# A change to a kernel

A Trainium2 kernel in raw Bass. Each change is traced through the code before it is run; then its result is given, and at the end why.

## The inputs

From the reference program:

~~~python
kernel_name = 'mk_conv_seq_d2_conv_nchw96_d1e003'
~~~

The reference program's inputs, by name, type and shape:

~~~text
x: float32 [16, 96, 64, 64]
L0_conv_fc1_w: float32 [96, 96]
L0_conv_fc1_b: float32 [96]
L0_conv_fc1_s: float32 [96]
L0_conv_fc1_t: float32 [96]
L0_conv_ew: float32 [192, 192]
L0_conv_eb: float32 [192]
L0_conv_es: float32 [192]
L0_conv_et: float32 [192]
L0_conv_fc2_w: float32 [96, 192]
L0_conv_fc2_b: float32 [96]
L0_conv_fc2_s: float32 [96]
L0_conv_fc2_t: float32 [96]
L1_conv_w1: float32 [576, 96]
L1_conv_g1: float32 [576]
L1_conv_b1: float32 [576]
L1_conv_m1: float32 [576]
L1_conv_v1: float32 [576]
L1_conv_wd: float32 [576, 1, 3, 3]
L1_conv_gd: float32 [576]
L1_conv_bd: float32 [576]
L1_conv_md: float32 [576]
L1_conv_vd: float32 [576]
L1_conv_w2: float32 [96, 576]
L1_conv_g2: float32 [96]
L1_conv_b2: float32 [96]
L1_conv_m2: float32 [96]
L1_conv_v2: float32 [96]
~~~

## The kernel

This version passes the check below. Parts that the changes do not touch are left out, as marked.

~~~python
import concourse.bass as bass
from concourse import mybir
from contextlib import ExitStack
B, C, H, W = 16, 96, 64, 64
WS = 8
NODES = WS * WS
O = 2 * C
KN = 8
HID = 576
FULL, HALF = HID // 128, HID % 128
PAIRS = (H // WS) * (W // WS) // 2
CHUNKS = H // WS
PPC = PAIRS // CHUNKS
CW = WS * W
STRIP = 16
STRIPS = H // STRIP
SLOTS = PAIRS // STRIPS
TAPS = 9
MISC = 3
PADW = W + 2
ONE128 = 128
NPAIRS, NSTRIPS = B * PAIRS, B * STRIPS
def valid(v, n):
    return not isinstance(v, int) or 0 <= v < n
FC1_AT = {5: (0, 7), 6: (1, 0), 13: (1, 1), 14: (1, 2), 21: (1, 3), 22: (1, 4), 29: (1, 5), 30: (1, 6)}
SSQ_AT = {2: (0, 5), 3: (0, 6), 6: (0, 7), 10: (1, 0), 18: (1, 1), 19: (1, 2), 22: (1, 3), 26: (1, 4)}
FC1_FIRST = {16: (1, 0), 17: (1, 1), 19: (1, 2), 20: (1, 3), 22: (1, 4), 29: (1, 5), 30: (1, 6)}
SSQ_FIRST = {17: (1, 0), 18: (1, 1), 20: (1, 2), 22: (1, 3), 26: (1, 4)}
NORMS_AT = 7
INV_AT = {8: 0}
ROWS_AT = 9
XN_AT = {11: 0, 12: 1, 13: 2, 14: 3}
# ... lines 33 to 36 left out
RELU2_AT = {6: [0], 7: [1], 10: [2], 11: [3, 4]}
W2_AT = {12: 0, 14: 1, 15: 2, 16: 3}
TAP_COUNTS = [5, 4, 5, 5, 5, 5, 6, 5]
ORDER = ('ssq', 'fc1', 'inv', 'fc2', 'w1', 'w2')
ADD_AT = {o + 1: q for o, q in W2_AT.items() if q % 2 == 1}
STORE_AT = {o + 2: q for o, q in W2_AT.items() if q % 2 == 1}
FIRST = [(g, k) for k in range(1, TAPS) for g in (0, 1)]
SECOND = [(g, k) for k in range(1, TAPS) for g in (2, 3, 4)]
TAP_AT = {2 + n: (FIRST + SECOND)[sum(TAP_COUNTS[:n]):sum(TAP_COUNTS[:n + 1])]
          for n in range(SLOTS)}
def w1_slot(gr, m):
    return next(o for o, parts in W1_AT.items() if (gr, m) in parts)
def due_in(table, b, p):
    found = []
    for o in sorted(table, reverse=True):
        if (p - o) % SLOTS == 0:
            k = (p - o) // SLOTS - 2
            if valid(STRIPS * b + k, NSTRIPS):
                found.append((o, k % STRIPS, STRIPS * b + k, table[o]))
    return found
def misc_jobs(b, p):
    jobs = []
    half = p // 16
    bi = b + half
# ... lines 61 to 63 left out
    for kind, table in (("ssq", SSQ_FIRST if first else SSQ_AT), ("fc1", FC1_FIRST if first else FC1_AT)):
# ... lines 65 to 67 left out
                jobs.append((kind, b + ahead, c))
    if q in INV_AT and valid(bi, B):
        jobs.append(("inv", bi, c0 + INV_AT[q]))
    if p % 4 == 1:
        bc, c = (b, (p - 5) // 4) if p >= 5 else (b - 1, CHUNKS - 1)
        if valid(bc, B):
            jobs.append(("fc2", bc, c))
# ... lines 75 to 78 left out
    jobs.sort(key=lambda job: ORDER.index(job[0]))
    return jobs
PART_STARTS = (0.25, 0.5, 0.75)
def part_of(jobs, part):
    return [k for k in range(len(jobs)) if sum(k >= f * len(jobs) for f in PART_STARTS) == part]
def jobs_in(b, upto=PAIRS):
    return sum(len(misc_jobs(b, p)) for p in range(16 if b < 0 else 0, upto))
PER_IMAGE = jobs_in(1)
BEFORE = {-1: 0, 0: jobs_in(-1)}
# ... lines 88 to 91 left out
def jobs_before(b):
    return BEFORE[b] if isinstance(b, int) else BEFORE[1] + (b - 1) * PER_IMAGE
def job_at(b, p, kind, which):
    n = 0
    for pp in range(16 if isinstance(b, int) and b < 0 else 0, PAIRS):
        for j in misc_jobs(b, pp):
            n += 1
            if pp == p and j[0] == kind and j[-1] == which:
                return jobs_before(b) + n
    raise AssertionError((b, p, kind, which))
def bank_of(b, p, k):
    if not isinstance(b, int):
        b = 1
    return (jobs_in(b, p) + k) % MISC
def bank_free(b, p, k):
    if not isinstance(b, int):
        b = 1
    i = jobs_in(b, p) + k
    if i >= MISC:
        return MISC
    backs = []
    for n in [] if b < 0 else [jobs_in(0), jobs_in(1)] if b == 1 else [jobs_in(b - 1)]:
        backs += [i + n - j for j in range(n) if j % MISC == i % MISC][-1:]
    return min(backs, default=i + 1)
def when(b, p, ago):
    p -= ago
    return (b, p) if p >= 0 else (b - 1, p + PAIRS)
def tap_number(s, g, k):
    k -= 1
    return s * 5 * (TAPS - 1) + (2 * k + g if g < 2 else 2 * (TAPS - 1) + 3 * k + g - 2) + 1
def due(count):
    return not isinstance(count, int) or count > 0
def build(nc, x, p97, p128, rows97, consts, consts128, consts16, out):
    f32, f16, u32 = mybir.dt.float32, mybir.dt.float16, mybir.dt.uint32
    ALU, ACT, AX = mybir.AluOpType, mybir.ActivationFunctionType, mybir.AxisListType
    ctx = ExitStack()
    with ctx:
        def sb(name, shape, dt=f32):
            return ctx.enter_context(nc.sbuf_tensor(name, shape, dt))
        def pb(name, shape):
            return ctx.enter_context(nc.psum_tensor(name, shape, f32))
        def sem(name):
            return ctx.enter_context(nc.semaphore(name))
        w97 = sb("w97", [C + 1, P97])
        w128 = sb("w128", [128, P128])
        cst = sb("cst", [128, CF])
        ones = sb("ones", [C, 1])
        eye128 = sb("eye128", [128, 128])
        c16 = sb("c16", [128, C16], f16)
        wVU = sb("wVU", [C + 1, 2, O])
        l0sc = sb("l0sc", [C, 2])
        bn = sb("bn", [128, 3, 5])
        sc1, sh1 = sb("sc1", [128, 5]), sb("sh1", [128, 5])
# ... lines 145 to 149 left out
        def col97(k):
            return w97[0:C, k:k + 1]
# ... lines 152 to 162 left out
        eye = cst[:, 81:81 + NODES]
        I2 = c16[:, 0:NODES]
        Imask = c16[:, 64:128]
        negI = c16[:, 192:256]
        LK = c16[:, 256:256 + KN * 128].rearrange("p (k m) -> p k m", k=KN)
# ... lines 168 to 172 left out
        ssq = sb("ssq", [128, 4 * PPC])
# ... lines 174 to 177 left out
        rows_dram = nc.dram_tensor("rows_dram", [2, 4 * CW], f32, kind="Internal").ap()
# ... lines 179 to 181 left out
        feat = sb("feat", [128, 2, 128], f16)
        featT = sb("featT", [128, 2, NODES], f16)
        VU = sb("VU", [128, 2, 2, O])
        MV = sb("MV", [128, 2, 2, (KN + 1) * NODES])
        g = sb("g", [128, 2, 3, NODES, KN + 1])
        gflat = g[:, 0].rearrange("p c n k -> p (c n k)")
        c16f = gflat[:, 0:C16]
        r97 = g[0:C + 1, 1].rearrange("p c n k -> p (c n k)")[:, 0:3 * O]
        hid = sb("hid", [128, 2, PPC, 3, NODES])
# ... lines 191 to 193 left out
        res = sb("res", [C, 2, CW])
        pmisc = [pb(f"pmisc{k}", [128, 512]) for k in range(MISC)]
        pscore = pb("pscore", [128, 512])
        pself = pb("pself", [128, 512])
        pvu = pb("pvu", [128, 512])
        pone = pvu[:, :].rearrange("p (k n) -> p k n", k=KN)
        pg = [pb(f"pg{k}", [128, 512]) for k in range(2)]
# ... lines 201 to 207 left out
        misc_ready, misc_evac = sem("misc_ready"), sem("misc_evac")
# ... lines 209 to 211 left out
        score_ready, top8_ready, idx_ready, a_ready, feat_ready = (sem(n) for n in (
            "score_ready", "top8_ready", "idx_ready", "a_ready", "feat_ready"))
        featT_ready, featT_evac, onehot_in, onehot_ready = (sem(n) for n in (
            "featT_ready", "featT_evac", "onehot_in", "onehot_ready"))
        vu_ready, vu_evac, gather_ready, self_ready, gelu_done, self_gelu = (sem(n) for n in (
            "vu_ready", "vu_evac", "gather_ready", "self_ready", "gelu_done", "self_gelu"))
        sp_passed, pool_passed, dve_passed = sem("sp_passed"), sem("pool_passed"), sem("dve_passed")
        hid_ready, tap0_done, tap_done, relu_done = (sem(n) for n in (
            "hid_ready", "tap0_done", "tap_done", "relu_done"))
        block = ctx.enter_context(nc.Block())
        def image_loop(eng, image, tail):
            image(-1, 16, PAIRS)
            image(0, 0, PAIRS)
            with eng.Fori(1, B - 2, 2) as b:
                image(b, 0, PAIRS)
                image(b + 1, 0, PAIRS)
            image(B - 1, 0, PAIRS)
            image(B, 0, tail)
        @block.sync
        def _(sp):
            xv = x.rearrange("b c row col -> b c (row col)")
            ov = out.rearrange("b c row col -> b c (row col)")
            def load_half(b, h):
                sp.dma_start(xin[:, h, :], xv[b, :, h * 4 * CW:(h + 1) * 4 * CW]).then_inc(xin_load[h], 16)
            sp.dma_start(w97[:, :], p97).then_inc(w97_load, 16)
            load_half(0, 0)
            sp.dma_start(w128[:, :], p128).then_inc(param_load, 16)
            sp.dma_start(r97[:, :], rows97).then_inc(param_load, 16)
            sp.dma_start(cst[:, :], consts).then_inc(param_load, 16)
            sp.dma_start(eye128[:, :], consts128).then_inc(param_load, 16)
            sp.dma_start(c16f[:, :], consts16).then_inc(param_load, 16)
            load_half(0, 1)
            def broadcast_norms(b, p, bi, h):
                n = 2 * bi + h
                fb, fp = when(b, p, ROWS_AT - 8)
                sp.wait_ge(misc_evac, job_at(fb, fp, "inv", 4 * h))
                sp.sem_inc(sp_passed, 1)
                sp.dma_start(rows_dram.rearrange("k (r n) -> (k r) n", n=128), norm_rows[:, :]).then_inc(rows_stored, 16)
                sp.wait_ge(rows_stored, 16 * (n + 1))
                sp.sem_inc(sp_passed, 1)
                if due(count := 4 * n):
                    sp.wait_ge(xn_ready, count)
                sp.sem_inc(sp_passed, 1)
                rows = invb[:, :, :].rearrange("p c n -> p (c n)")
                sp.dma_start(rows[0:C, :], rows_dram[0:1, :].to_broadcast([C, 4 * CW])).then_inc(rows_loaded, 16)
                sp.dma_start(rows[C:C + 1, :], rows_dram[1:2, :]).then_inc(rows_loaded, 16)
            def image(b, p0, p1):
                for p in range(p0, p1):
                    h = 1 if p < 16 else 0
                    if p % 16 == ROWS_AT and valid(b if h else b + 1, B):
                        broadcast_norms(b, p, b if h else b + 1, h)
                    if p in (1, 8) and valid(b, B) and valid(b + 1, B):
                        h = p // 8
                        if due(count := CHUNKS * b + 4 * h + 4):
                            sp.wait_ge(ysq_ready, count)
                        sp.sem_inc(sp_passed, 1)
                        load_half(b + 1, h)
                    for o, t, s, q in due_in(STORE_AT, b, p):
                        sp.wait_ge(out_sum[q // 2], 16 * (s + 1))
                        sp.sem_inc(sp_passed, 1)
                        c = 2 * t + q // 2
                        bs = b if p - o >= 2 * SLOTS else b - 1
                        sp.dma_start(ov[bs, :, c * CW:(c + 1) * CW], res[:, q // 2, :]).then_inc(
                            store_done[q // 2], 16)
            image_loop(sp, image, TAIL)
            for k in range(2):
                sp.wait_ge(store_done[k], 16 * NSTRIPS)
        @block.gpsimd
        def _(pool):
            pool.wait_ge(consts_ready, 2)
            xv = x.rearrange("b c row col -> b c (row col)")
            x1v = x1[:, :, :].rearrange("c row col -> c (row col)")
            def add_input(b, p, bc, c):
                pool.wait_ge(misc_evac, job_at(b, p, "fc2", c))
                pool.sem_inc(pool_passed, 1)
                nc.gpsimd.dma_start(x1v[:, c * CW:(c + 1) * CW], xv[bc, :, c * CW:(c + 1) * CW],
                                    accum_op=ALU.add).then_inc(x1_sum[c % 4], 16)
            def add_x1(b, p, o, t, s, q):
                fb, fp = when(b, p, 1)
                pool.wait_ge(misc_evac, job_at(fb, fp, "w2", q))
                pool.sem_inc(pool_passed, 1)
                c = 2 * t + q // 2
                nc.gpsimd.dma_start(res[:, q // 2, :], x1v[:, c * CW:(c + 1) * CW],
                                    accum_op=ALU.add).then_inc(out_sum[q // 2], 16)
            def inverse_norms(b, p, bi, h):
                n = 2 * bi + h
                fb, fp = when(b, p, 1)
                if due(count := job_at(fb, fp, "ssq", 4 * h + 3)):
                    pool.wait_ge(misc_evac, count)
                if due(count := 32 * n):
                    pool.wait_ge(rows_loaded, count)
                pool.sem_inc(pool_passed, 1)
                inv = norms[:, 0, :]
                nc.gpsimd.tensor_scalar(clamped[:, :], ssq[:, :], 1e-24, None, ALU.max).then_inc(pool_step, 1)
                pool.wait_ge(pool_step, 4 * n + 1)
                nc.gpsimd.tensor_tensor(inv, clamped[:, :], expo[:, 0:1].to_broadcast([128, 4 * PPC]),
                                        ALU.pow).then_inc(pool_step, 1)
                pool.wait_ge(pool_step, 4 * n + 2)
                nc.gpsimd.tensor_tensor(sqn[:, 0, :], ssq[:, :], inv, ALU.mult).then_inc(pool_step, 1)
                pool.wait_ge(pool_step, 4 * n + 3)
                nc.gpsimd.tensor_tensor(sqn[:, 1, :], sqn[:, 0, :], inv, ALU.mult).then_inc(pool_step, 1)
                pool.wait_ge(pool_step, 4 * n + 4)
                pool.sem_inc(pool_passed, 1)
                nc.gpsimd.tensor_scalar(norms[:, 1, :], sqn[:, 1, :], -0.5, None, ALU.mult).then_inc(inv_ready, 1)
            def stationary_copy(bi, c):
                pool.wait_ge(xn_ready, CHUNKS * bi + c + 1)
                if due(count := PPC * (CHUNKS * bi + c - 3)):
                    pool.wait_ge(score_ready, count)
                pool.sem_inc(pool_passed, 1)
                nc.gpsimd.tensor_copy(xs[0:C, c % 4, :], xn[0:C, c % 4, :]).then_inc(xs_ready, 1)
            def image(b, p0, p1):
                for p in range(p0, p1):
                    h = 1 if p < 16 else 0
                    bi = b if h else b + 1
                    if p % 16 == NORMS_AT and valid(bi, B):
                        inverse_norms(b, p, bi, h)
                    for o, t, s, q in due_in(ADD_AT, b, p):
                        add_x1(b, p, o, t, s, q)
                    if p % 16 in XN_AT and valid(bi, B):
                        stationary_copy(bi, 4 * h + XN_AT[p % 16])
                    if p % 4 == 1:
                        bc, c = (b, (p - 5) // 4) if p >= 5 else (b - 1, CHUNKS - 1)
                        if valid(bc, B):
                            add_input(b, p, bc, c)
            image_loop(pool, image, TAIL)
        @block.tensor
        def _(pe):
            def shared_job(b, p, k, job):
# ... lines 340 to 351 left out
                elif kind == "ssq":
                    bi, c = job[1:]
                    if due(count := CHUNKS * bi + c + 1):
                        pe.wait_ge(ysq_ready, count)
                    for j in range(PPC):
                        last = nc.tensor.matmul(ps[:, j:j + 1], ysq[:, c % 2, j * 128:(j + 1) * 128], ones[:, :],
                                                start=True, stop=True)
                elif kind == "inv":
                    bi, c = job[1:]
                    pe.wait_ge(inv_ready, 2 * bi + c // 4 + 1)
                    last = nc.tensor.matmul(ps[0:8 * PPC, 0:128], norms[:, :, :].rearrange("p k j -> p (k j)"),
                                            eye128[:, :], start=True, stop=True)
                elif kind == "fc2":
                    bc, c = job[1:]
                    if due(count := PAIRS * bc + PPC * (c + 1)):
                        pe.wait_ge(hid_ready, count)
                    hc = hid[:, c % 2]
                    pw = ps[0:C, :].rearrange("p (q win n) -> p q win n", q=PPC, win=2)
                    for w in range(2):
                        nc.tensor.matmul(pw[:, :, w, :], fc2T[:, 1 + w, :], hc[:, :, 2, :], start=(w == 0),
                                         stop=False)
                    last = nc.tensor.matmul(ps[0:C, :].rearrange("p (q n) -> p q n", q=PPC), fc2T[:, 0, :],
                                            hc[:, :, 0:2, :].rearrange("p q win n -> p q (win n)"), start=False,
                                            stop=True)
                elif kind == "w1":
                    t, s, (gr, m) = job[1:]
                    if gr == 0 and m == 0:
                        for c in range(2 * t + 1 if t else 0, min(2 * t + 2, CHUNKS - 1) + 1):
                            pe.wait_ge(x1_sum[c % 4], 8 * (s - t) + 16 * (c // 4 + 1))
                    top = STRIP * t - 1
                    if gr < FULL:
# ... lines 383 to 407 left out
            def pair(p):
                p %= PAIRS
                return p // PPC, (p % PPC) * 128
            def scores(b, P, p):
                c, o = pair(p)
                if o == 0:
                    if due(count := CHUNKS * b + p // PPC + 1):
                        pe.wait_ge(xs_ready, count)
                if due(count := P):
                    pe.wait_ge(idx_ready, count)
                S = pscore[:, 0:NODES]
                for w in range(2):
                    at = slice(o + 64 * w, o + 64 * w + 64)
                    nc.tensor.matmul(S[64 * w:64 * w + 64, :], xs[:, c % 4, at], xn[:, c % 4, at], start=True, stop=False)
                for w in range(2):
                    last = nc.tensor.matmul(S[64 * w:64 * w + 64, :], Imask, negI, start=False, stop=True)
                last.then_inc(score_ready, 1)
            def feature_transpose(P, p):
                if due(count := P + 1):
                    pe.wait_ge(feat_ready, count)
                if due(count := P - 2):
                    pe.wait_ge(self_gelu, count)
                if due(count := P):
                    pe.wait_ge(featT_evac, count)
                nc.tensor.matmul(pself[:, 256:320], feat[:, p % 2, :], I2,
                                 start=True, stop=True).then_inc(featT_ready, 1)
            def expand(P, p):
                if due(count := P + 1):
                    pe.wait_ge(featT_evac, count)
                if due(count := P):
                    pe.wait_ge(vu_evac, count)
                for k in range(KN):
                    last = nc.tensor.matmul(pone[:, k, :], LK[:, k, :], featT[:, p % 2, :], start=True, stop=True)
                last.then_inc(onehot_in, 1)
            def values(P, p):
                c, o = pair(p)
                if due(count := P + 1):
                    pe.wait_ge(onehot_ready, count)
                for w in range(2):
                    nodes = y[:, c, o + NODES * w:o + NODES * (w + 1)]
                    for k in range(2):
                        h = 64 * (w ^ k)
                        last = nc.tensor.matmul(pvu[h:h + 64, O * w:O * (w + 1)], nodes, wVU[:, k, :], start=True,
                                                stop=True)
                last.then_inc(vu_ready, 1)
            def gather(P, p, part):
                n = 3 * P + part
                if due(count := n - 1):
                    pe.wait_ge(gelu_done, count)
                ps = pg[(3 * p + part) % 2]
                r = p % 2
                cols = [MV[:, r, w, 0:KN * NODES] for w in range(2)]
                if part < 2:
                    last = nc.tensor.matmul(ps[:, :], VU[:, r, part, 0:ONE128], cols[part], start=True, stop=True)
                else:
                    for w in range(2):
                        last = nc.tensor.matmul(ps[64 * w:64 * w + 64, :], VU[:, r, w, ONE128:O], cols[w],
                                                start=True, stop=True)
                last.then_inc(gather_ready, 1)
            def self_full(P, p):
                r = p % 2
                if due(count := P):
                    pe.wait_ge(self_gelu, count)
                pe.wait_ge(featT_evac, P + 3 if not isinstance(P, int) else min(P + 3, NPAIRS))
                for w in range(2):
                    nc.tensor.matmul(pself[:, 64 * w:64 * w + 64], VU[:, r, w, 0:ONE128], MV[:, r, w, KN * NODES:],
                                     start=True, stop=True)
            def self_half(P, p):
                r = p % 2
                for w in range(2):
                    last = nc.tensor.matmul(pself[64 * w:64 * w + 64, 128:192], VU[:, r, w, ONE128:O],
                                            MV[:, r, w, KN * NODES:], start=True, stop=True)
                last.then_inc(self_ready, 1)
            pe.wait_ge(consts_ready, 1)
            def image(b, p0, p1):
                for p in range(p0, p1):
                    P = PAIRS * b + p
                    if isinstance(b, int) and b == -1 and p == 16 + NORMS_AT:
                        pe.wait_ge(consts_ready, 2)
                    jobs = misc_jobs(b, p)
                    if valid(P + 3, NPAIRS):
                        scores(b, P + 3, p + 3)
                    if valid(P, NPAIRS):
                        if due(count := P + 1):
                            pe.wait_ge(onehot_ready, count)
                        if due(count := P + 1):
                            pe.wait_ge(vu_evac, count)
                        gather(P, p, 0)
                    if valid(P + 2, NPAIRS):
                        feature_transpose(P + 2, p + 2)
                    for k in part_of(jobs, 0):
                        shared_job(b, p, k, jobs[k])
                    if valid(P + 1, NPAIRS):
                        expand(P + 1, p + 1)
                    if valid(P, NPAIRS):
                        gather(P, p, 1)
                    for k in part_of(jobs, 1):
                        shared_job(b, p, k, jobs[k])
                    for k in part_of(jobs, 2) + part_of(jobs, 3):
                        shared_job(b, p, k, jobs[k])
                    if valid(P, NPAIRS):
                        self_full(P, p)
                    if valid(P + 1, NPAIRS):
                        values(P + 1, p + 1)
                    if valid(P, NPAIRS):
                        gather(P, p, 2)
                    if valid(P, NPAIRS):
                        self_half(P, p)
            image_loop(pe, image, TAIL)
        @block.scalar
        def _(act):
            def shared_evac(b, p, k, job):
                n = jobs_before(b) + jobs_in(b if isinstance(b, int) else 1, p) + k
                ps = pmisc[bank_of(b, p, k)]
                kind = job[0]
                act.wait_ge(misc_ready, n + 1)
                if kind == "fc1":
                    bi, c = job[1:]
                    if due(count := PAIRS * (bi - 1) + PPC * (c + 1)):
                        act.wait_ge(vu_ready, count)
                    if due(count := CHUNKS * (bi - 1) + c + 1):
                        act.wait_ge(xn_ready, count)
# ... lines 530 to 535 left out
                elif kind == "ssq":
                    bi, c = job[1:]
                    if c % 4 == 0:
                        if due(count := 2 * bi + c // 4):
                            act.wait_ge(inv_ready, count)
                    nc.scalar.activation(ssq[:, (c % 4) * PPC:(c % 4 + 1) * PPC], ps[:, 0:PPC],
                                         ACT.Copy).then_inc(misc_evac, 1)
                elif kind == "inv":
                    bi, c = job[1:]
                    if due(count := 16 * (2 * bi + c // 4)):
                        act.wait_ge(rows_stored, count)
                    nc.scalar.activation(norm_rows[:, :], ps[0:8 * PPC, 0:128], ACT.Copy).then_inc(misc_evac, 1)
                elif kind == "fc2":
                    bc, c = job[1:]
                    src = ps[0:C, :].rearrange("p (win row col) -> p win row col", win=WS, row=WS)
                    dst = x1[:, c * WS:(c + 1) * WS, :].rearrange("p row (win col) -> p win row col", win=WS)
                    nc.scalar.activation(dst, src, ACT.Identity, bias=l0sc[:, 1:2]).then_inc(misc_evac, 1)
                elif kind == "w1":
                    t, s, (gr, m) = job[1:]
                    if m == 0:
                        if due(count := tap_number(s - 1, gr, TAPS - 1)):
                            act.wait_ge(tap_done, count)
                    sc, sh = sc1[:, gr:gr + 1], sh1[:, gr:gr + 1]
                    if gr < FULL:
# ... lines 560 to 570 left out
                    else:
# ... lines 572 to 576 left out
                        else:
# ... lines 578 to 580 left out
                            for u in range(2):
# ... lines 582 to 586 left out
                                last = nc.scalar.activation(
                                    hpad[h:h + 64, gr, r0:r1, 1:W + 1],
                                    ps[h:h + 64, o:o + (r1 - r0) * W].rearrange("p (row col) -> p row col", col=W),
                                    ACT.Relu, bias=sh[h:h + 64, :], scale=sc[h:h + 64, :])
                            last.then_inc(misc_evac, 1)
                else:
                    t, s, q = job[1:]
                    cc = q // 2
                    if q % 2 == 0:
                        if due(count := 16 * s):
                            act.wait_ge(store_done[cc], count)
                    nc.scalar.activation(res[:, cc, (q % 2) * 4 * W:(q % 2 + 1) * 4 * W], ps[0:C, 0:4 * W],
                                         ACT.Identity, bias=sc2[:, 1:2]).then_inc(misc_evac, 1)
            def featT_copy(P, p):
                act.wait_ge(featT_ready, P + 1)
                if due(count := P - 1):
                    act.wait_ge(onehot_in, count)
                nc.scalar.activation(featT[:, p % 2, :], pself[:, 256:320], ACT.Copy).then_inc(featT_evac, 1)
            def feature_square(P, p):
                act.wait_ge(a_ready, P + 1)
                nc.scalar.activation(feat[:, p % 2, 2 * KN:4 * KN], feat[:, p % 2, 0:2 * KN], ACT.Square).then_inc(feat_ready, 1)
            def onehot(P, p):
                act.wait_ge(onehot_in, P + 1)
                if due(count := P - 1):
                    act.wait_ge(self_ready, count)
                for w in range(2):
                    h = 64 * w
                    last = nc.scalar.activation(MV[h:h + 64, p % 2, w, 0:KN * NODES].rearrange("p (n k) -> p n k", k=KN),
                                                pone[h:h + 64, :, :].rearrange("p k n -> p n k"), ACT.Relu,
                                                bias=nbias[h:h + 64, :], scale=1.0)
                last.then_inc(onehot_ready, 1)
            def vu_copy(P, p):
                act.wait_ge(vu_ready, P + 1)
                r = p % 2
                nc.scalar.activation(VU[:, r, :, :], pvu[:, 0:2 * O].rearrange("p (win o) -> p win o", win=2),
                                     ACT.Copy).then_inc(vu_evac, 1)
            def gelu(P, p, part):
                act.wait_ge(gather_ready, 3 * P + part + 1)
                if part == 0:
                    if due(count := P - 1):
                        act.wait_ge(hid_ready, count)
                nc.scalar.activation(g[:, p % 2, part, :, 0:KN],
                                     pg[(3 * p + part) % 2][:, :].rearrange("p (n k) -> p n k", k=KN),
                                     ACT.Gelu).then_inc(gelu_done, 1)
            def gelu_self(P, p):
                act.wait_ge(self_ready, P + 1)
                nc.scalar.activation(g[:, p % 2, :, :, KN],
                                     pself[:, 0:192].rearrange("p (c n) -> p c n", c=3),
                                     ACT.Gelu).then_inc(self_gelu, 1)
            def tap0(b, p, o, t, gr):
                m = 2 if gr < FULL else 1
                fb, fp = when(b, p, o - w1_slot(gr, m))
                act.wait_ge(misc_evac, job_at(fb, fp, "w1", (gr, m)))
                rows = STRIP if gr < FULL else STRIP // 2
                nc.scalar.activation(acc[:, t % 2, gr, 0:rows * W].rearrange("p (row col) -> p row col", col=W),
                                     hpad[:, gr, 0:rows, 0:W], ACT.Copy, scale=wd[:, gr, 0:1]).then_inc(tap0_done, 1)
            def relu2(s, par, gr):
                if due(count := tap_number(s, gr, TAPS - 1)):
                    act.wait_ge(tap_done, count)
                n = STRIP * W if gr < FULL else STRIP * W // 2
                nc.scalar.activation(acc[:, par, gr, 0:n], acc[:, par, gr, 0:n], ACT.Relu,
                                     bias=shd[:, gr:gr + 1], scale=scd[:, gr:gr + 1]).then_inc(relu_done, 1)
# ... lines 649 to 653 left out
            def image(b, p0, p1):
                for p in range(p0, p1):
                    P = PAIRS * b + p
                    if isinstance(b, int) and b == -1 and p == 16 + NORMS_AT:
                        act.wait_ge(consts_ready, 2)
                    jobs = misc_jobs(b, p)
                    h = 1 if p < 16 else 0
                    bi = b if h else b + 1
                    if valid(P, NPAIRS):
                        gelu(P, p, 0)
                    if valid(P + 2, NPAIRS):
                        featT_copy(P + 2, p + 2)
                    for k in part_of(jobs, 0):
                        shared_evac(b, p, k, jobs[k])
                    for o, t, s, groups in due_in(TAP0_AT, b, p):
                        for gr in groups:
                            tap0(b, p, o, t, gr)
                    if valid(P + 1, NPAIRS):
                        onehot(P + 1, p + 1)
                    if valid(P, NPAIRS):
                        gelu(P, p, 1)
                    for k in part_of(jobs, 1):
                        shared_evac(b, p, k, jobs[k])
                    for k in part_of(jobs, 2) + part_of(jobs, 3):
                        shared_evac(b, p, k, jobs[k])
                    if valid(P + 1, NPAIRS):
                        vu_copy(P + 1, p + 1)
                    if valid(P + 3, NPAIRS):
                        feature_square(P + 3, p + 3)
                    if valid(P, NPAIRS):
                        gelu(P, p, 2)
                        gelu_self(P, p)
                    for o, t, s, groups in due_in(TAP0_LATE, b, p):
                        for gr in groups:
                            tap0(b, p, o, t, gr)
                    for _, t, s, groups in due_in(RELU2_AT, b, p):
                        for gr in groups:
                            relu2(s, t % 2, gr)
            image_loop(act, image, TAIL)
        @block.vector
        def _(dve):
            steps = [0]
            def step(ins):
                steps[0] += 1
                ins.then_inc(dve_setup, 1)
                dve.wait_ge(dve_setup, steps[0])
# ... lines 700 to 711 left out
            nc.vector.memset(expo[:, :], -0.5)
            dve.wait_ge(param_load, 80)
            EPS = 1e-5
            nc.vector.tensor_scalar(bn[:, 0, :], bnp[:, 3, :], EPS, None, ALU.add).then_inc(bn_sqrt_in, 1)
            nc.vector.tensor_scalar(bn[:, 1, :], bnp[:, 7, :], EPS, None, ALU.add).then_inc(bn_sqrt_in, 1)
            nc.vector.tensor_scalar(tmp2[:, 0:1], col97(V97 + 9), EPS, None, ALU.add).then_inc(bn_sqrt_in, 1)
            nc.vector.tensor_scalar(v2_row, v2_row, EPS, None, ALU.add).then_inc(bn_sqrt_in, 1)
            step(nc.vector.tensor_copy(c16[:, :], c16f[:, :]))
            for r in range(2):
                for w in range(2):
                    v, u = 64 * w, 64 * (1 - w)
                    nc.vector.tensor_copy(MV[v:v + 64, r, w, KN * NODES:], eye[v:v + 64, :])
                    nc.vector.tensor_copy(MV[u:u + 64, r, w, KN * NODES:], eye[u:u + 64, :])
                    step(nc.vector.tensor_copy(MV[u:u + 64, r, w, 0:KN * NODES].rearrange("p (n k) -> p n k", k=KN),
                                               eye[u:u + 64, :].unsqueeze(2).to_broadcast([64, NODES, KN])))
            es = r97[:, 0:O]
            step(nc.vector.tensor_tensor(wVU[:, 1, :], r97[:, O:2 * O], r97[:, 2 * O:3 * O], ALU.subtract))
            step(nc.vector.tensor_tensor(wVU[:, 1, :], wVU[:, 1, :], es, ALU.mult))
            step(nc.vector.tensor_tensor(wVU[:, 0, :], r97[:, 2 * O:3 * O], es, ALU.mult))
            step(nc.vector.tensor_tensor(wVU[C:C + 1, 1, :], wVU[C:C + 1, 1, :],
                                         w97[C:C + 1, 0:O], ALU.add))
            dve.wait_ge(bn_sqrt_out, 3)
            step(nc.vector.reciprocal(bn[:, 0:2, :], bn[:, 0:2, :]))
            step(nc.vector.reciprocal(tmp2[:, 0:1], tmp2[:, 0:1]))
# ... lines 736 to 746 left out
            def largest(P, p):
                if due(count := P + 1):
                    dve.wait_ge(score_ready, count)
                dve.sem_inc(dve_passed, 1)
                nc.vector.max(top8[:, p % 2, :], pscore[:, 0:NODES]).then_inc(top8_ready, 1)
            def indices(P, p):
                r = p % 2
                if due(count := P + 1):
                    dve.wait_ge(top8_ready, count)
                dve.sem_inc(dve_passed, 1)
                nc.vector.max_index(idx[:, r, :], top8[:, r, :], pscore[:, 0:NODES]).then_inc(idx_ready, 1)
            def feature_a(P, p):
                r = p % 2
                if due(count := P + 1):
                    dve.wait_ge(idx_ready, count)
                if due(count := P - 1):
                    dve.wait_ge(featT_ready, count)
                nc.vector.scalar_tensor_tensor(out=feat[:, r, 0:2 * KN].rearrange("p (win k) -> p win k", win=2),
                                               in0=idx[:, r, :].unsqueeze(1).to_broadcast([128, 2, KN]),
                                               scalar=-32.0, in1=maskw, op0=ALU.add, op1=ALU.mult).then_inc(a_ready, 1)
            def normalise(b, p, bi, c):
                dve.wait_ge(rows_loaded, 32 * (2 * bi + c // 4 + 1))
                if due(count := PPC * (CHUNKS * bi + c - 3)):
                    dve.wait_ge(score_ready, count)
                if due(count := CHUNKS * bi + c - 3):
                    dve.wait_ge(xs_ready, count)
                nc.vector.tensor_tensor(xn[:, c % 4, :], y[:, c, :], invb[:, c % 4, :], ALU.mult).then_inc(xn_ready, 1)
            def maxima(P, p):
                c, j, r = (p % PAIRS) // PPC, p % PPC, p % 2
                if due(count := P + 1):
                    dve.wait_ge(self_gelu, count)
                nc.vector.tensor_reduce(hid[:, c % 2, j, :, :], g[:, r], op=ALU.max, axis=AX.X).then_inc(hid_ready, 1)
            def tap(s, sp_, gr, k):
                dy, dx = k // 3, k % 3
                n = STRIP if gr < FULL else STRIP // 2
                src = hpad[:, gr, dy:dy + n, dx:dx + W]
                dst = acc[:, sp_, gr, 0:n * W].rearrange("p (row col) -> p row col", col=W)
                wk = wd[:, gr, k:k + 1]
                if k == 1:
                    dve.wait_ge(tap0_done, 5 * s + gr + 1)
                else:
                    dve.wait_ge(tap_done, tap_number(s, gr, k - 1))
                nc.vector.scalar_tensor_tensor(out=dst, in0=src, scalar=wk, in1=dst, op0=ALU.mult,
                                               op1=ALU.add).then_inc(tap_done, 1)
            def image(b, p0, p1):
                for p in range(p0, p1):
                    P = PAIRS * b + p
                    taps = [(s, t % 2, gr, k) for _, t, s, entries in due_in(TAP_AT, b, p) for gr, k in entries]
                    new = valid(P + 3, NPAIRS)
                    h = 1 if p < 16 else 0
                    bi = b if h else b + 1
                    for a in taps[0:2]:
                        tap(*a)
                    if new:
                        largest(P + 3, p + 3)
                    if p % 16 in XN_AT and valid(bi, B):
                        normalise(b, p, bi, 4 * h + XN_AT[p % 16])
                    for a in taps[2:3]:
                        tap(*a)
                    if new:
                        indices(P + 3, p + 3)
                    for a in taps[3:4]:
                        tap(*a)
                    if new:
                        feature_a(P + 3, p + 3)
                    if valid(P - 1, NPAIRS):
                        maxima(P - 1, p - 1)
                    for a in taps[4:]:
                        tap(*a)
            image_loop(dve, image, TAIL)
TAIL = SLOTS + max(STORE_AT) + 1
P97 = C + HID + 12
P128 = 12 * C + 45 + 40
CF = 81 + NODES
C16 = 256 + KN * 128
def kernel(**inputs):
# ... lines 823 to 826 left out
    def l0(n):
        return f["L0_conv_" + n]
    def l1(n):
        return f["L1_conv_" + n]
    def grouped(v):
        v = v.reshape(HID, -1)
        full = v[:FULL * 128].reshape(FULL, 128, -1).transpose(1, 0, 2)
        half = np.concatenate([v[FULL * 128:]] * 2, 0)[:, None, :]
        return np.concatenate([full, half], 1)
# ... lines 836 to 860 left out
    eye = np.eye(NODES, dtype=np.float32)
# ... lines 862 to 880 left out
    args = [nc.dram_tensor(f"in_{n}_dram", a.shape, mybir.dt.from_np(a.dtype), kind="ExternalInput").ap()
            for n, a in arrays.items()]
    out = nc.dram_tensor("out_0_dram", f["x"].shape, mybir.dt.float32, kind="ExternalOutput").ap()
# ... lines 884 to 887 left out
~~~

## The check

Each version is built for the chip and then run in the instruction-level simulator with its race detector on. The run must end, and the outputs must be finite and agree with the reference within bounds. A version can fail by a data race, a semaphore race, a deadlock, NaN or inf, wrong values, a read of memory that it has not written, or a refusal by the build. The simulator fills memory that was never written with NaN and refuses most reads of bytes that still belong to an earlier tile.

## Change 1, to the kernel above

~~~diff
--- before.py
+++ after.py
@@ -37,7 +37,8 @@
 RELU2_AT = {6: [0], 7: [1], 10: [2], 11: [3, 4]}
 W2_AT = {12: 0, 14: 1, 15: 2, 16: 3}
 TAP_COUNTS = [5, 4, 5, 5, 5, 5, 6, 5]
-ORDER = ('ssq', 'fc1', 'inv', 'fc2', 'w1', 'w2')
+SELF_AT = {0: 'self_full', 2: 'self_half'}
+ORDER = ('ssq', 'fc1', 'inv', 'self_full', 'self_half', 'fc2', 'w1', 'w2')
 ADD_AT = {o + 1: q for o, q in W2_AT.items() if q % 2 == 1}
 STORE_AT = {o + 2: q for o, q in W2_AT.items() if q % 2 == 1}
 FIRST = [(g, k) for k in range(1, TAPS) for g in (0, 1)]
@@ -68,6 +69,8 @@
                 jobs.append((kind, b + ahead, c))
     if q in INV_AT and valid(bi, B):
         jobs.append(("inv", bi, c0 + INV_AT[q]))
+    if p % 4 in SELF_AT and valid(b, B):
+        jobs.append((SELF_AT[p % 4], b, p // PPC))
     if p % 4 == 1:
         bc, c = (b, (p - 5) // 4) if p >= 5 else (b - 1, CHUNKS - 1)
         if valid(bc, B):
@@ -138,7 +141,7 @@
         ones = sb("ones", [C, 1])
         eye128 = sb("eye128", [128, 128])
         c16 = sb("c16", [128, C16], f16)
-        wVU = sb("wVU", [C + 1, 2, O])
+        wVU = sb("wVU", [C + 1, 3, O])
         l0sc = sb("l0sc", [C, 2])
         bn = sb("bn", [128, 3, 5])
         sc1, sh1 = sb("sc1", [128, 5]), sb("sh1", [128, 5])
@@ -182,8 +185,9 @@
         feat = sb("feat", [128, 2, 128], f16)
         featT = sb("featT", [128, 2, NODES], f16)
         VU = sb("VU", [128, 2, 2, O])
-        MV = sb("MV", [128, 2, 2, (KN + 1) * NODES])
-        g = sb("g", [128, 2, 3, NODES, KN + 1])
+        MV = sb("MV", [128, 2, 2, KN * NODES])
+        g = sb("g", [128, 2, 3, NODES, KN])
+        gself = sb("gself", [128, 2, PPC, 3, NODES])
         gflat = g[:, 0].rearrange("p c n k -> p (c n k)")
         c16f = gflat[:, 0:C16]
         r97 = g[0:C + 1, 1].rearrange("p c n k -> p (c n k)")[:, 0:3 * O]
@@ -194,7 +198,7 @@
         res = sb("res", [C, 2, CW])
         pmisc = [pb(f"pmisc{k}", [128, 512]) for k in range(MISC)]
         pscore = pb("pscore", [128, 512])
-        pself = pb("pself", [128, 512])
+        pfeat = pb("pfeat", [128, 512])
         pvu = pb("pvu", [128, 512])
         pone = pvu[:, :].rearrange("p (k n) -> p k n", k=KN)
         pg = [pb(f"pg{k}", [128, 512]) for k in range(2)]
@@ -213,8 +217,8 @@
             "score_ready", "top8_ready", "idx_ready", "a_ready", "feat_ready"))
         featT_ready, featT_evac, onehot_in, onehot_ready = (sem(n) for n in (
             "featT_ready", "featT_evac", "onehot_in", "onehot_ready"))
-        vu_ready, vu_evac, gather_ready, self_ready, gelu_done, self_gelu = (sem(n) for n in (
-            "vu_ready", "vu_evac", "gather_ready", "self_ready", "gelu_done", "self_gelu"))
+        vu_ready, vu_evac, gather_ready, gelu_done, chunk_ready = (sem(n) for n in (
+            "vu_ready", "vu_evac", "gather_ready", "gelu_done", "chunk_ready"))
         sp_passed, pool_passed, dve_passed = sem("sp_passed"), sem("pool_passed"), sem("dve_passed")
         hid_ready, tap0_done, tap_done, relu_done = (sem(n) for n in (
             "hid_ready", "tap0_done", "tap_done", "relu_done"))
@@ -363,8 +367,8 @@
                                             eye128[:, :], start=True, stop=True)
                 elif kind == "fc2":
                     bc, c = job[1:]
-                    if due(count := PAIRS * bc + PPC * (c + 1)):
-                        pe.wait_ge(hid_ready, count)
+                    if due(count := CHUNKS * bc + c + 1):
+                        pe.wait_ge(chunk_ready, count)
                     hc = hid[:, c % 2]
                     pw = ps[0:C, :].rearrange("p (q win n) -> p q win n", q=PPC, win=2)
                     for w in range(2):
@@ -373,6 +377,15 @@
                     last = nc.tensor.matmul(ps[0:C, :].rearrange("p (q n) -> p q n", q=PPC), fc2T[:, 0, :],
                                             hc[:, :, 0:2, :].rearrange("p q win n -> p q (win n)"), start=False,
                                             stop=True)
+                elif kind == "self_full":
+                    bi, c = job[1:]
+                    last = nc.tensor.matmul(ps[:, :], wVU[:, 2, 0:ONE128], y[:, c, :], start=True, stop=True)
+                elif kind == "self_half":
+                    bi, c = job[1:]
+                    yc = y[:, c, :].rearrange("p (q win n) -> p q win n", q=PPC, win=2)
+                    for w in range(2):
+                        last = nc.tensor.matmul(ps[64 * w:64 * w + 64, 0:PPC * NODES].rearrange("p (q n) -> p q n", q=PPC),
+                                                wVU[:, 2, ONE128:O], yc[:, :, w, :], start=True, stop=True)
                 elif kind == "w1":
                     t, s, (gr, m) = job[1:]
                     if gr == 0 and m == 0:
@@ -425,11 +438,9 @@
             def feature_transpose(P, p):
                 if due(count := P + 1):
                     pe.wait_ge(feat_ready, count)
-                if due(count := P - 2):
-                    pe.wait_ge(self_gelu, count)
                 if due(count := P):
                     pe.wait_ge(featT_evac, count)
-                nc.tensor.matmul(pself[:, 256:320], feat[:, p % 2, :], I2,
+                nc.tensor.matmul(pfeat[:, 0:NODES], feat[:, p % 2, :], I2,
                                  start=True, stop=True).then_inc(featT_ready, 1)
             def expand(P, p):
                 if due(count := P + 1):
@@ -456,7 +467,7 @@
                     pe.wait_ge(gelu_done, count)
                 ps = pg[(3 * p + part) % 2]
                 r = p % 2
-                cols = [MV[:, r, w, 0:KN * NODES] for w in range(2)]
+                cols = [MV[:, r, w, :] for w in range(2)]
                 if part < 2:
                     last = nc.tensor.matmul(ps[:, :], VU[:, r, part, 0:ONE128], cols[part], start=True, stop=True)
                 else:
@@ -464,20 +475,6 @@
                         last = nc.tensor.matmul(ps[64 * w:64 * w + 64, :], VU[:, r, w, ONE128:O], cols[w],
                                                 start=True, stop=True)
                 last.then_inc(gather_ready, 1)
-            def self_full(P, p):
-                r = p % 2
-                if due(count := P):
-                    pe.wait_ge(self_gelu, count)
-                pe.wait_ge(featT_evac, P + 3 if not isinstance(P, int) else min(P + 3, NPAIRS))
-                for w in range(2):
-                    nc.tensor.matmul(pself[:, 64 * w:64 * w + 64], VU[:, r, w, 0:ONE128], MV[:, r, w, KN * NODES:],
-                                     start=True, stop=True)
-            def self_half(P, p):
-                r = p % 2
-                for w in range(2):
-                    last = nc.tensor.matmul(pself[64 * w:64 * w + 64, 128:192], VU[:, r, w, ONE128:O],
-                                            MV[:, r, w, KN * NODES:], start=True, stop=True)
-                last.then_inc(self_ready, 1)
             pe.wait_ge(consts_ready, 1)
             def image(b, p0, p1):
                 for p in range(p0, p1):
@@ -505,14 +502,10 @@
                         shared_job(b, p, k, jobs[k])
                     for k in part_of(jobs, 2) + part_of(jobs, 3):
                         shared_job(b, p, k, jobs[k])
-                    if valid(P, NPAIRS):
-                        self_full(P, p)
                     if valid(P + 1, NPAIRS):
                         values(P + 1, p + 1)
                     if valid(P, NPAIRS):
                         gather(P, p, 2)
-                    if valid(P, NPAIRS):
-                        self_half(P, p)
             image_loop(pe, image, TAIL)
         @block.scalar
         def _(act):
@@ -545,6 +538,17 @@
                     if due(count := 16 * (2 * bi + c // 4)):
                         act.wait_ge(rows_stored, count)
                     nc.scalar.activation(norm_rows[:, :], ps[0:8 * PPC, 0:128], ACT.Copy).then_inc(misc_evac, 1)
+                elif kind == "self_full" or kind == "self_half":
+                    bi, c = job[1:]
+                    if kind == "self_full":
+                        if due(count := CHUNKS * bi + c - 1):
+                            act.wait_ge(chunk_ready, count)
+                        src = ps[:, :].rearrange("p (q win n) -> p q win n", q=PPC, win=2)
+                        dst = gself[:, c % 2, :, 0:2, :]
+                    else:
+                        src = ps[:, 0:PPC * NODES].rearrange("p (q n) -> p q n", q=PPC)
+                        dst = gself[:, c % 2, :, 2, :]
+                    nc.scalar.activation(dst, src, ACT.Gelu).then_inc(misc_evac, 1)
                 elif kind == "fc2":
                     bc, c = job[1:]
                     src = ps[0:C, :].rearrange("p (win row col) -> p win row col", win=WS, row=WS)
@@ -601,17 +605,17 @@
                 act.wait_ge(featT_ready, P + 1)
                 if due(count := P - 1):
                     act.wait_ge(onehot_in, count)
-                nc.scalar.activation(featT[:, p % 2, :], pself[:, 256:320], ACT.Copy).then_inc(featT_evac, 1)
+                nc.scalar.activation(featT[:, p % 2, :], pfeat[:, 0:NODES], ACT.Copy).then_inc(featT_evac, 1)
             def feature_square(P, p):
                 act.wait_ge(a_ready, P + 1)
                 nc.scalar.activation(feat[:, p % 2, 2 * KN:4 * KN], feat[:, p % 2, 0:2 * KN], ACT.Square).then_inc(feat_ready, 1)
             def onehot(P, p):
                 act.wait_ge(onehot_in, P + 1)
-                if due(count := P - 1):
-                    act.wait_ge(self_ready, count)
+                if due(count := 3 * P - 3):
+                    act.wait_ge(gather_ready, count)
                 for w in range(2):
                     h = 64 * w
-                    last = nc.scalar.activation(MV[h:h + 64, p % 2, w, 0:KN * NODES].rearrange("p (n k) -> p n k", k=KN),
+                    last = nc.scalar.activation(MV[h:h + 64, p % 2, w, :].rearrange("p (n k) -> p n k", k=KN),
                                                 pone[h:h + 64, :, :].rearrange("p k n -> p n k"), ACT.Relu,
                                                 bias=nbias[h:h + 64, :], scale=1.0)
                 last.then_inc(onehot_ready, 1)
@@ -625,14 +629,9 @@
                 if part == 0:
                     if due(count := P - 1):
                         act.wait_ge(hid_ready, count)
-                nc.scalar.activation(g[:, p % 2, part, :, 0:KN],
+                nc.scalar.activation(g[:, p % 2, part, :, :],
                                      pg[(3 * p + part) % 2][:, :].rearrange("p (n k) -> p n k", k=KN),
                                      ACT.Gelu).then_inc(gelu_done, 1)
-            def gelu_self(P, p):
-                act.wait_ge(self_ready, P + 1)
-                nc.scalar.activation(g[:, p % 2, :, :, KN],
-                                     pself[:, 0:192].rearrange("p (c n) -> p c n", c=3),
-                                     ACT.Gelu).then_inc(self_gelu, 1)
             def tap0(b, p, o, t, gr):
                 m = 2 if gr < FULL else 1
                 fb, fp = when(b, p, o - w1_slot(gr, m))
@@ -682,7 +681,6 @@
                         feature_square(P + 3, p + 3)
                     if valid(P, NPAIRS):
                         gelu(P, p, 2)
-                        gelu_self(P, p)
                     for o, t, s, groups in due_in(TAP0_LATE, b, p):
                         for gr in groups:
                             tap0(b, p, o, t, gr)
@@ -719,12 +717,12 @@
             step(nc.vector.tensor_copy(c16[:, :], c16f[:, :]))
             for r in range(2):
                 for w in range(2):
-                    v, u = 64 * w, 64 * (1 - w)
-                    nc.vector.tensor_copy(MV[v:v + 64, r, w, KN * NODES:], eye[v:v + 64, :])
-                    nc.vector.tensor_copy(MV[u:u + 64, r, w, KN * NODES:], eye[u:u + 64, :])
-                    step(nc.vector.tensor_copy(MV[u:u + 64, r, w, 0:KN * NODES].rearrange("p (n k) -> p n k", k=KN),
+                    u = 64 * (1 - w)
+                    step(nc.vector.tensor_copy(MV[u:u + 64, r, w, :].rearrange("p (n k) -> p n k", k=KN),
                                                eye[u:u + 64, :].unsqueeze(2).to_broadcast([64, NODES, KN])))
             es = r97[:, 0:O]
+            step(nc.vector.tensor_tensor(wVU[:, 2, :], r97[:, O:2 * O], es, ALU.mult))
+            step(nc.vector.tensor_tensor(wVU[C:C + 1, 2, :], wVU[C:C + 1, 2, :], w97[C:C + 1, 0:O], ALU.add))
             step(nc.vector.tensor_tensor(wVU[:, 1, :], r97[:, O:2 * O], r97[:, 2 * O:3 * O], ALU.subtract))
             step(nc.vector.tensor_tensor(wVU[:, 1, :], wVU[:, 1, :], es, ALU.mult))
             step(nc.vector.tensor_tensor(wVU[:, 0, :], r97[:, 2 * O:3 * O], es, ALU.mult))
@@ -773,9 +771,16 @@
                 nc.vector.tensor_tensor(xn[:, c % 4, :], y[:, c, :], invb[:, c % 4, :], ALU.mult).then_inc(xn_ready, 1)
             def maxima(P, p):
                 c, j, r = (p % PAIRS) // PPC, p % PPC, p % 2
-                if due(count := P + 1):
-                    dve.wait_ge(self_gelu, count)
+                if due(count := 3 * P + 3):
+                    dve.wait_ge(gelu_done, count)
                 nc.vector.tensor_reduce(hid[:, c % 2, j, :, :], g[:, r], op=ALU.max, axis=AX.X).then_inc(hid_ready, 1)
+            def join_self(b, p, bc, c):
+                if due(count := PAIRS * bc + PPC * (c + 1)):
+                    dve.wait_ge(hid_ready, count)
+                fb, fp = when(b, p, p % PPC + PPC - max(SELF_AT))
+                dve.wait_ge(misc_evac, job_at(fb, fp, "self_half", c))
+                dve.sem_inc(dve_passed, 1)
+                nc.vector.tensor_tensor(hid[:, c % 2], hid[:, c % 2], gself[:, c % 2], ALU.max).then_inc(chunk_ready, 1)
             def tap(s, sp_, gr, k):
                 dy, dx = k // 3, k % 3
                 n = STRIP if gr < FULL else STRIP // 2
@@ -811,6 +816,10 @@
                         feature_a(P + 3, p + 3)
                     if valid(P - 1, NPAIRS):
                         maxima(P - 1, p - 1)
+                    if p % PPC == 0:
+                        bc, c = (b, p // PPC - 1) if p else (b - 1, CHUNKS - 1)
+                        if valid(bc, B):
+                            join_self(b, p, bc, c)
                     for a in taps[4:]:
                         tap(*a)
             image_loop(dve, image, TAIL)
~~~

### Trace

**Step 1. The hunks in order.**
- `SELF_AT`, `ORDER`, `misc_jobs`: two more shared jobs per chunk, at pairs 4c and 4c+2, of images 0 to 15 only.
- `wVU` gets a third slab. `MV` and `g` lose their ninth column. `gself` is new.
- Bank `pself` becomes `pfeat`. Semaphores `self_ready` and `self_gelu` go; `chunk_ready` comes.
- `fc2` waits on `chunk_ready`; PE gets `self_full` and `self_half` jobs on `pmisc`.
- `feature_transpose` loses a wait; the per-pair self matmuls go, with their `self_gelu` and `featT_evac` waits.
- ACT: Gelu evacuations into `gself`; `onehot` waits on `gather_ready`; `gelu_self` goes.
- DVE: setup of `MV` and `wVU[:, 2]`; `maxima` waits on `gelu_done`; `join_self` is new.

**Step 2. Is the new arithmetic the old one?** The old self term summed V and U through the two `eye` halves. That is y times slab 0 plus slab 1, where slab 0 is `r97[:, 2O:3O]*es` and slab 1 is `(r97[:, O:2O]-r97[:, 2O:3O])*es` plus the `w97` row. The sum is `r97[:, O:2O]*es` plus that row, which is what slab 2 holds. The max of Gelu over nine columns equals the max of eight joined with the ninth. The values agree.

**Step 3. Layout.** For chunk c, y has 512 columns (q, win, n), since a pair sits at `(p % PPC) * 128` and a window at +64. `self_full` writes [128, 512], one bank, and lands in `gself[:, c%2, :, 0:2, :]`. `self_half` puts window w at partitions 64w with 256 columns (q, n), landing in index 2. This matches `hid[:, c%2, j, 3, n]`. The two half matmuls both have start=True but lie in different quadrants; the Trainium skill's PSUM page makes the bit clearing per bank and quadrant, so neither disturbs the other.

**Step 4. Setup buffers.** `c16f` takes 1280 floats of a `g` half that now has 3·64·8 = 1536; `r97` takes 576. Both fit. In `MV`, setup writes partitions u = 64(1-w) for each r, w, and `onehot` writes 64w to 64w+63, so all 128 partitions have data. `wVU[:, 2]` is written after `param_load` 80, by chained `step`s. Its `w97` row is also used by the existing slab 1 add, and no `w97_load` wait is printed between the two places, so that wait is earlier, in the omitted lines. Both operands start at partition 96.

**Step 5. Is y[:, c] written before `self_full` reads it?** PE at pair 4c-3 runs `scores` for pair 4c, which waits `xs_ready >= 8b+c+1`. That follows `xn_ready`, whose `normalise` reads y after the norms made from it. The job at pair 4c comes later on PE. For image 0, chunk 0, the scores run at pair 29 of image -1, after `consts_ready` 2. Closed.

**Step 6. Could fc1 of the next image overwrite y[:, c] too early?** The fc1 evacuation waits `vu_ready >= 32(bi-1)+4(c+1)`, the values of pair 4c+3. PE issues these at iteration 4c+2, after every shared job of that iteration, `self_half` included. Matmuls complete in program order by the TensorE page, so the count covers both reads. Chunk 7: `self_half` at 30, values of pair 31 in the same iteration, fc1 at pair 5 of the next image. It holds there too.

**Step 7. `gself` reuse.** `self_full` evacuation waits `chunk_ready >= 8bi+c-1`. With bi=0: c=0 gives -1, c=1 gives 0, c=2 gives 1, the join of chunk 0. `self_half` follows on ACT. The join of c-2 is at DVE iteration 4(c-1), four iterations earlier, so no cycle appears.

**Step 8. `join_self` indices.** At p=4, c=0: ago = 0+4-2 = 2, so the job is at pair 2, which is `self_half` of chunk 0. At p=0: (b-1, 30), chunk 7, 4·7+2 = 30. For the loop's first b=1, the symbolic b-1 gives `BEFORE[1] - PER_IMAGE + n`, which counts back from the end of image 0. Does image 0 have the same jobs at pairs 30 and 31? The printed strip offsets with residues 6 and 7 that are at most 15 give k >= 0, as (30-14)/8-2 = 0 and (31-15)/8-2 = 0. The w1 table is omitted. At b=16, p=0 the integer path serves chunk 7 of image 15.

**Step 9. `hid`.** `join_self` waits `hid_ready >= 32bc+4(c+1)` after `maxima` of pair 4c+3 in the same iteration, so the read after write on DVE is fenced. `fc2` at pair 4c+5 waits `chunk_ready >= 8bc+c+1`. The next writer of this half is `maxima` of pair 4(c+2), which waits `gelu_done >= 3P+3`; its last gather follows that `fc2` on PE. No overlap.

**Step 10. Waits that went with the removed blocks.** `g`: gelu part 0 waits `hid_ready >= P-1`, so `maxima` of P-2 has read. `MV`: `onehot` waits `gather_ready >= 3P-3`, all three gathers of P-2. `VU`: `vu_copy(P+1)` follows `values(P+1)`, issued after gather 2 of P-1. `pfeat`: one writer, waiting `featT_evac >= P`, one reader waiting `featT_ready`. The removed `self_gelu` and `featT_evac` waits on PE guarded only the shared bank `pself`, which no longer holds self results.

**Step 11. Bank rotation.** `bank_of` and `bank_free` are computed from `jobs_in`, so the sixteen extra jobs shift them together. Past an image boundary the distance is at least i+1, so a job never waits on itself. The waits that use it are in omitted lines. Could jobs pushed to later parts make `tap0` wait on an evacuation later on the same ACT queue? Part 0 holds only the first quarter and w1 sorts near the end, so an early `tap0` would already need an earlier slot; the table itself is omitted.

**Step 12. Legality and space.** Gelu reads PSUM on ACT, `join_self` is SBUF only with both inputs at partition 0, and PE outputs are fp32 in PSUM. Banks stay at 3+1+1+1+2 = 8. SBUF grows by 6144+768-1024-1536 = 4352 bytes per partition; the total cannot be formed, and the visible large buffers leave room.

**Step 13. Weighing.** No fault follows from the printed lines. The riskiest new access is the PE read of `y[:, c, :]` against the next fc1 evacuation, closed by the `vu_ready` wait in `shared_evac`. The remaining doubt lies in the omitted tables and the SBUF total. The forecast is that the version should pass.

Verdict before the run: it passes the check (chance of passing: 86 in 100).

### Result

The version passed the check.

## Why change 1 passed

A near version failed with a data race:

~~~text
PsumBankConflict: PSUM bank conflict (core 0): PE WRITE(pscore) and the earlier DVE READ(pscore) both use PSUM bank 4, partitions 0-31, and nothing orders them: the earlier instruction is DVE instruction #51 and engine PE is only synchronized with DVE instructions through #48.
Prior Instruction I-13361 : DVE MaxIndex out=[dt.uint32@idx_set+8:[[16, 128], [1, 8]]] in=[dt.float32@top8_set+8:[[16, 128], [1, 8]], dt.float32@pscore_set:[[512, 128], [1, 64]]]  update:S[idx_ready]++1
[cut]
~~~

From that version to this one:

~~~diff
--- before.py
+++ after.py
@@ -17,5 +17,5 @@
 SLOTS = PAIRS // STRIPS
 TAPS = 9
-MISC = 4
+MISC = 3
 PADW = W + 2
 ONE128 = 128
@@ -199,4 +199,5 @@
         pmisc = [pb(f"pmisc{k}", [128, 512]) for k in range(MISC)]
         pscore = pb("pscore", [128, 512])
+        pfeat = pb("pfeat", [128, 512])
         pvu = pb("pvu", [128, 512])
         pone = pvu[:, :].rearrange("p (k n) -> p k n", k=KN)
@@ -440,5 +441,5 @@
                 if due(count := P):
                     pe.wait_ge(featT_evac, count)
-                nc.tensor.matmul(pscore[:, 256:320], feat[:, p % 2, :], I2,
+                nc.tensor.matmul(pfeat[:, 0:NODES], feat[:, p % 2, :], I2,
                                  start=True, stop=True).then_inc(featT_ready, 1)
             def expand(P, p):
@@ -605,5 +606,5 @@
                 if due(count := P - 1):
                     act.wait_ge(onehot_in, count)
-                nc.scalar.activation(featT[:, p % 2, :], pscore[:, 256:320], ACT.Copy).then_inc(featT_evac, 1)
+                nc.scalar.activation(featT[:, p % 2, :], pfeat[:, 0:NODES], ACT.Copy).then_inc(featT_evac, 1)
             def feature_square(P, p):
                 act.wait_ge(a_ready, P + 1)
~~~

The tightest place is the bank of the feature transpose. In iteration P, PE issues `scores(b, P + 3, p + 3)` and then `feature_transpose(P + 2, p + 2)`. The transpose waits `feat_ready` for pair P+2, which follows from `a_ready` and `idx_ready` of that pair. Nothing makes it wait for `largest` and `indices` of pair P+3, which may be reading `pscore` then.

This version is safe because the transpose writes `pfeat[:, 0:NODES]`, a tensor with its own bank. Its only reader, `featT_copy`, waits `featT_ready`, and the next transpose waits `featT_evac`. Against the near version, `MISC` falls from 4 to 3, its value before change 1, which pays for that bank: 3 + 1 + 1 + 1 + 2 = 8.

The near version had `MISC = 4` and put the transpose in `pscore[:, 256:320]`. The message names a PE write and the `MaxIndex` read of `pscore`, bank 4, with PE synchronized only through DVE #48, not #51. The part of it that is printed does not name the PE instruction. Of the printed PE writers of `pscore` it can only be the transpose: the other, `scores`, waits `idx_ready` for every earlier pair and is unchanged in the version that passes.

The columns are disjoint, but the PSUM skill page says that two engines on one bank and quadrant collide at any address. That rule, which the message also applies, decides the case. The chip was not run.

The trace in hindsight. Step 10 decided it on the point that the near run tests: "`pfeat`: one writer, waiting `featT_evac >= P`, one reader waiting `featT_ready`". It did not compare the transpose with the `pscore` readers, which a separate bank makes unnecessary; step 12's eight banks recount correctly. Step 13 called the read of `y[:, c, :]` the riskiest access; step 6 closes it correctly. Steps 4, 8 and 11 leaned on omitted lines for the `w97_load` wait, the w1 table and the bank waits. Step 12 left the SBUF total open, though its 4352 bytes recount correctly. The pass settles these doubts for the build and simulator only.

To carry over. When a matmul output moves to another PSUM tensor, check its semaphore chain against every other engine's access to that bank and quadrant, for the neighbouring pairs in flight too; disjoint columns do not separate them.
